# Splitting the group 0 expert-output load into two transfers and combining group 0 in two halves on the Vector engine

A Trainium2 kernel in raw Bass, reviewed for correctness before it was run.

## The reference

~~~python
import numpy as np
import jax
import jax.numpy as jnp
def _softmax(x, axis=-1):
    return jax.nn.softmax(x, axis=axis)
def _gelu(x):
    return jax.nn.gelu(x, approximate=True)
def _silu(x):
    return jax.nn.silu(x)
def _sigmoid(x):
    return jax.nn.sigmoid(x)
def _layernorm(x, axis=-1, eps=1e-05):
    m = jnp.mean(x, axis=axis, keepdims=True)
    v = jnp.var(x, axis=axis, keepdims=True)
    return (x - m) / jnp.sqrt(v + eps)
def _scatter_add(tgt, idx, src, axis=0):
    return tgt.at[idx].add(src)
def _segment_sum(src, seg, n):
    return jax.ops.segment_sum(src, seg, n)
kernel_name = 'mk_macaron_d1_jaxref_r8_1b28fb'
def setup_inputs(seed: int=0):
    np.random.seed(seed)
    _w = jnp.asarray
    def _L0_attn_setup():
        import jax, jax.numpy as jnp
        import numpy as np
        from jax import lax
        D_MODEL = 128
        D_STATE = 128
        D_CONV = 4
        EXPAND = 2
        HEADDIM = 64
        D_INNER = EXPAND * D_MODEL
        NHEADS = D_INNER // HEADDIM
        CONV_DIM = D_INNER + 2 * D_STATE
        D_IN_PROJ = 2 * D_INNER + 2 * D_STATE + NHEADS
        B_SZ, L_SEQ = (4, 256)
        EPS = 1e-05
        def _mamba_block(x, in_proj_w, conv_w, conv_b, dt_bias, A_log, D, norm_w, out_proj_w, ln_w, ln_b):
            b, l, _ = x.shape
            zxbcdt = jnp.einsum('bld,ed->ble', x, in_proj_w)
            z = zxbcdt[..., :D_INNER]
            xBC = zxbcdt[..., D_INNER:D_INNER + CONV_DIM]
            dt = jax.nn.softplus(zxbcdt[..., D_INNER + CONV_DIM:] + dt_bias)
            xBC_t = xBC.transpose(0, 2, 1)
            conv = lax.conv_general_dilated(xBC_t, conv_w[:, None, :], (1,), [(D_CONV - 1, 0)], feature_group_count=CONV_DIM, dimension_numbers=('NCW', 'OIW', 'NCW'))
            xBC = jax.nn.silu(conv + conv_b[:, None]).transpose(0, 2, 1)
            x_ssm = xBC[..., :D_INNER].reshape(b, l, NHEADS, HEADDIM)
            Bm = xBC[..., D_INNER:D_INNER + D_STATE]
            Cm = xBC[..., D_INNER + D_STATE:]
            A = -jnp.exp(A_log)
            dA = jnp.exp(dt * A)
            def step(h, inp):
                dA_t, x_t, B_t, C_t, dt_t = inp
                dBx = dt_t[:, :, None, None] * x_t[..., None] * B_t[:, None, None, :]
                h = h * dA_t[:, :, None, None] + dBx
                y = jnp.einsum('bhpn,bn->bhp', h, C_t)
                return (h, y)
            h0 = jnp.zeros((b, NHEADS, HEADDIM, D_STATE), dtype=x.dtype)
            inputs = (dA.transpose(1, 0, 2), x_ssm.transpose(1, 0, 2, 3), Bm.transpose(1, 0, 2), Cm.transpose(1, 0, 2), dt.transpose(1, 0, 2))
            _, ys = lax.scan(step, h0, inputs)
            y = ys.transpose(1, 0, 2, 3) + D[None, None, :, None] * x_ssm
            y = y.reshape(b, l, D_INNER)
            y = y * jax.nn.silu(z)
            y = y * lax.rsqrt(jnp.mean(y * y, axis=-1, keepdims=True) + EPS) * norm_w
            y = jnp.einsum('bld,ed->ble', y, out_proj_w) + x
            mu = jnp.mean(y, axis=-1, keepdims=True)
            var = jnp.mean((y - mu) ** 2, axis=-1, keepdims=True)
            return (y - mu) * lax.rsqrt(var + EPS) * ln_w + ln_b
        key = jax.random.key(seed)
        ks = jax.random.split(key, 10)
        x = jax.random.normal(ks[0], (B_SZ, L_SEQ, D_MODEL), dtype=jnp.float32)
        in_proj_w = jax.random.normal(ks[1], (D_IN_PROJ, D_MODEL), dtype=jnp.float32) * 0.02
        conv_w = jax.random.normal(ks[2], (CONV_DIM, D_CONV), dtype=jnp.float32) * 0.2
        conv_b = jax.random.normal(ks[3], (CONV_DIM,), dtype=jnp.float32) * 0.02
        dt_bias = jax.random.normal(ks[4], (NHEADS,), dtype=jnp.float32) * 0.5
        A_log = jnp.log(jax.random.uniform(ks[5], (NHEADS,), minval=1.0, maxval=16.0, dtype=jnp.float32))
        D = 1.0 + 0.1 * jax.random.normal(ks[6], (NHEADS,), dtype=jnp.float32)
        norm_w = jnp.ones((D_INNER,), dtype=jnp.float32)
        out_proj_w = jax.random.normal(ks[7], (D_MODEL, D_INNER), dtype=jnp.float32) * 0.02
        ln_w = jnp.ones((D_MODEL,), dtype=jnp.float32)
        ln_b = jnp.zeros((D_MODEL,), dtype=jnp.float32)
        return {'x': x, 'in_proj_w': in_proj_w, 'conv_w': conv_w, 'conv_b': conv_b, 'dt_bias': dt_bias, 'A_log': A_log, 'D': D, 'norm_w': norm_w, 'out_proj_w': out_proj_w, 'ln_w': ln_w, 'ln_b': ln_b}
    _L0_attn_in = _L0_attn_setup()
    def _L0_ffn_setup():
        import jax, jax.numpy as jnp
        import numpy as np
        TOP_K = 2
        def _moe(x, Wr, br, W1, b1, W2, b2):
            B, S, D = x.shape
            E = Wr.shape[1]
            xt = x.reshape(-1, D)
            logits = xt @ Wr + br
            top_vals, top_idx = jax.lax.top_k(logits, TOP_K)
            mask = jnp.zeros_like(logits, dtype=bool).at[jnp.arange(xt.shape[0])[:, None], top_idx].set(True)
            sparse_logits = jnp.where(mask, logits, -jnp.inf)
            gate = jax.nn.softmax(sparse_logits, axis=-1)
            h = jax.nn.relu(jnp.einsum('td,edh->teh', xt, W1) + b1)
            y = jnp.einsum('teh,ehd->ted', h, W2) + b2
            out = jnp.einsum('ted,te->td', y, gate)
            return out.reshape(B, S, D)
        key = jax.random.key(seed)
        ks = jax.random.split(key, 5)
        B, S, D, E, H = (2, 256, 128, 8, 512)
        scale = 1.0 / np.sqrt(D)
        return {'x': jax.random.normal(ks[0], (B, S, D), dtype=jnp.float32), 'Wr': jax.random.normal(ks[1], (D, E), dtype=jnp.float32) * scale, 'br': jnp.zeros((E,), dtype=jnp.float32), 'W1': jax.random.normal(ks[2], (E, D, H), dtype=jnp.float32) * scale, 'b1': jnp.zeros((E, H), dtype=jnp.float32), 'W2': jax.random.normal(ks[3], (E, H, D), dtype=jnp.float32) * (1.0 / np.sqrt(H)), 'b2': jnp.zeros((E, D), dtype=jnp.float32)}
    _L0_ffn_in = _L0_ffn_setup()
    _d = {'L0_attn_x': _L0_attn_in['x'], 'L0_attn_in_proj_w': _L0_attn_in['in_proj_w'], 'L0_attn_conv_w': _L0_attn_in['conv_w'], 'L0_attn_conv_b': _L0_attn_in['conv_b'], 'L0_attn_dt_bias': _L0_attn_in['dt_bias'], 'L0_attn_A_log': _L0_attn_in['A_log'], 'L0_attn_D': _L0_attn_in['D'], 'L0_attn_norm_w': _L0_attn_in['norm_w'], 'L0_attn_out_proj_w': _L0_attn_in['out_proj_w'], 'L0_attn_ln_w': _L0_attn_in['ln_w'], 'L0_attn_ln_b': _L0_attn_in['ln_b'], 'L0_ffn_Wr': _L0_ffn_in['Wr'], 'L0_ffn_br': _L0_ffn_in['br'], 'L0_ffn_W1': _L0_ffn_in['W1'], 'L0_ffn_b1': _L0_ffn_in['b1'], 'L0_ffn_W2': _L0_ffn_in['W2'], 'L0_ffn_b2': _L0_ffn_in['b2']}
    _x0 = _d['L0_attn_x']
    _d['L0_attn_x'] = jax.random.normal(jax.random.fold_in(jax.random.key(seed), 1), (4, 512, 128), dtype=_x0.dtype)
    del _x0
    return _d
def reference(L0_attn_x, L0_attn_in_proj_w, L0_attn_conv_w, L0_attn_conv_b, L0_attn_dt_bias, L0_attn_A_log, L0_attn_D, L0_attn_norm_w, L0_attn_out_proj_w, L0_attn_ln_w, L0_attn_ln_b, L0_ffn_Wr, L0_ffn_br, L0_ffn_W1, L0_ffn_b1, L0_ffn_W2, L0_ffn_b2):
    def _L0_attn_ref(x, in_proj_w, conv_w, conv_b, dt_bias, A_log, D, norm_w, out_proj_w, ln_w, ln_b):
        import jax, jax.numpy as jnp
        import numpy as np
        from jax import lax
        D_MODEL = 128
        D_STATE = 128
        D_CONV = 4
        EXPAND = 2
        HEADDIM = 64
        D_INNER = EXPAND * D_MODEL
        NHEADS = D_INNER // HEADDIM
        CONV_DIM = D_INNER + 2 * D_STATE
        D_IN_PROJ = 2 * D_INNER + 2 * D_STATE + NHEADS
        B_SZ, L_SEQ = (4, 256)
        EPS = 1e-05
        def _mamba_block(x, in_proj_w, conv_w, conv_b, dt_bias, A_log, D, norm_w, out_proj_w, ln_w, ln_b):
            b, l, _ = x.shape
            zxbcdt = jnp.einsum('bld,ed->ble', x, in_proj_w)
            z = zxbcdt[..., :D_INNER]
            xBC = zxbcdt[..., D_INNER:D_INNER + CONV_DIM]
            dt = jax.nn.softplus(zxbcdt[..., D_INNER + CONV_DIM:] + dt_bias)
            xBC_t = xBC.transpose(0, 2, 1)
            conv = lax.conv_general_dilated(xBC_t, conv_w[:, None, :], (1,), [(D_CONV - 1, 0)], feature_group_count=CONV_DIM, dimension_numbers=('NCW', 'OIW', 'NCW'))
            xBC = jax.nn.silu(conv + conv_b[:, None]).transpose(0, 2, 1)
            x_ssm = xBC[..., :D_INNER].reshape(b, l, NHEADS, HEADDIM)
            Bm = xBC[..., D_INNER:D_INNER + D_STATE]
            Cm = xBC[..., D_INNER + D_STATE:]
            A = -jnp.exp(A_log)
            dA = jnp.exp(dt * A)
            def step(h, inp):
                dA_t, x_t, B_t, C_t, dt_t = inp
                dBx = dt_t[:, :, None, None] * x_t[..., None] * B_t[:, None, None, :]
                h = h * dA_t[:, :, None, None] + dBx
                y = jnp.einsum('bhpn,bn->bhp', h, C_t)
                return (h, y)
            h0 = jnp.zeros((b, NHEADS, HEADDIM, D_STATE), dtype=x.dtype)
            inputs = (dA.transpose(1, 0, 2), x_ssm.transpose(1, 0, 2, 3), Bm.transpose(1, 0, 2), Cm.transpose(1, 0, 2), dt.transpose(1, 0, 2))
            _, ys = lax.scan(step, h0, inputs)
            y = ys.transpose(1, 0, 2, 3) + D[None, None, :, None] * x_ssm
            y = y.reshape(b, l, D_INNER)
            y = y * jax.nn.silu(z)
            y = y * lax.rsqrt(jnp.mean(y * y, axis=-1, keepdims=True) + EPS) * norm_w
            y = jnp.einsum('bld,ed->ble', y, out_proj_w) + x
            mu = jnp.mean(y, axis=-1, keepdims=True)
            var = jnp.mean((y - mu) ** 2, axis=-1, keepdims=True)
            return (y - mu) * lax.rsqrt(var + EPS) * ln_w + ln_b
        return _mamba_block(x, in_proj_w, conv_w, conv_b, dt_bias, A_log, D, norm_w, out_proj_w, ln_w, ln_b)
    def _L0_ffn_ref(x, Wr, br, W1, b1, W2, b2):
        import jax, jax.numpy as jnp
        import numpy as np
        TOP_K = 2
        def _moe(x, Wr, br, W1, b1, W2, b2):
            B, S, D = x.shape
            E = Wr.shape[1]
            xt = x.reshape(-1, D)
            logits = xt @ Wr + br
            top_vals, top_idx = jax.lax.top_k(logits, TOP_K)
            mask = jnp.zeros_like(logits, dtype=bool).at[jnp.arange(xt.shape[0])[:, None], top_idx].set(True)
            sparse_logits = jnp.where(mask, logits, -jnp.inf)
            gate = jax.nn.softmax(sparse_logits, axis=-1)
            h = jax.nn.relu(jnp.einsum('td,edh->teh', xt, W1) + b1)
            y = jnp.einsum('teh,ehd->ted', h, W2) + b2
            out = jnp.einsum('ted,te->td', y, gate)
            return out.reshape(B, S, D)
        return _moe(x, Wr, br, W1, b1, W2, b2)
    x = L0_attn_x
    x = x + 0.5 * _L0_ffn_ref(_layernorm(x, axis=-1), L0_ffn_Wr, L0_ffn_br, L0_ffn_W1, L0_ffn_b1, L0_ffn_W2, L0_ffn_b2)
    x = x + _L0_attn_ref(_layernorm(x, axis=-1), L0_attn_in_proj_w, L0_attn_conv_w, L0_attn_conv_b, L0_attn_dt_bias, L0_attn_A_log, L0_attn_D, L0_attn_norm_w, L0_attn_out_proj_w, L0_attn_ln_w, L0_attn_ln_b)
    x = x + 0.5 * _L0_ffn_ref(_layernorm(x, axis=-1), L0_ffn_Wr, L0_ffn_br, L0_ffn_W1, L0_ffn_b1, L0_ffn_W2, L0_ffn_b2)
    return x
_drawn_inputs = setup_inputs
def setup_inputs(seed=0):
    import zlib
    import numpy as np
    out = dict(_drawn_inputs(seed))
    spreads = {'L0_attn_norm_w': (1.0, 0.2),
     'L0_attn_ln_w': (1.0, 0.2),
     'L0_attn_ln_b': (0.0, 0.1),
     'L0_ffn_br': (0.0, 0.1),
     'L0_ffn_b1': (0.0, 0.1),
     'L0_ffn_b2': (0.0, 0.1)}
    factors = {'L0_attn_dt_bias': 8.0, 'L0_attn_A_log': 8.0, 'L0_attn_D': 4.097}
    for name, (base, spread) in spreads.items():
        noise = np.random.default_rng([zlib.crc32(name.encode()), seed]).standard_normal(out[name].shape)
        drawn = base * np.exp(spread * noise) if base else spread * noise
        out[name] = jnp.asarray(drawn.astype(out[name].dtype))
    for name, factor in factors.items():
        out[name] = (out[name] * factor).astype(out[name].dtype)
    return out
~~~

## The kernel before

This version passed the check below.

Parts that the change does not touch are left out, as marked.

~~~python
import concourse.bass as bass
from concourse import mybir
from contextlib import ExitStack
F32 = mybir.dt.float32
F16 = mybir.dt.float16
BF16 = mybir.dt.bfloat16
I32 = mybir.dt.int32
U32 = mybir.dt.uint32
ALU = mybir.AluOpType
ACT = mybir.ActivationFunctionType
AX = mybir.AxisListType
ds = bass.ds
P = 128
BATCH, SEQ, D = 4, 512, 128
TOK = BATCH * SEQ
NT = TOK // P
NC = SEQ // P
NE, HID, KTOP = 8, 512, 2
HC = HID // P
NG = KTOP * NT
SLOT_TILES = NG + NE - 1
TRIO = 3
SLOTS = KTOP * TOK
DENSE = SLOTS // P
XG_RING, YS_RING = 8, 12
W1W = HID + HC
W2W = HC * D + 1
INNER, STATE, HEADS, HD, TAPS = 256, 128, 4, 64, 4
CONV = INNER + 2 * STATE
IC = INNER // P
VECS = NE * HC + CONV // P + IC + NE
EPS = 1e-5
LEAST_DECAY = -100.0
RSQRT_SEED = float(0x5F3759DF)
ROUND_TO_P = 1.5 * 2.0 ** 30
MID_PAIR = SLOTS // 2
ROOT_INNER = 16.0
assert ROOT_INNER ** 2 == INNER
Z0, DT0, X0 = 0, INNER, INNER + HEADS
WCOLS = 2 * INNER + 2 * STATE + HEADS
class Steps:
    def __init__(self, engine, sem):
        self.engine, self.sem, self.n = engine, sem, 0
    def done(self, instruction):
        instruction.then_inc(self.sem, 1)
        self.n += 1
    def settle(self):
        self.engine.wait_ge(self.sem, self.n)
    def link(self, instruction):
        self.done(instruction)
        self.settle()
BLOCKS = (2, 3, 0, 1, 4, 5)
def beyond(i, n):
    return not (isinstance(i, int) and i < n)
ARRIVALS = [(t,) for t in range(6)] + [(t, t + 1) for t in range(6, DENSE, 2)]
ARRIVAL_STEP = [t - 2 for t in range(6)] + [4, 5] + [(4 * p + 1) // 3 for p in range(5, DENSE // 2)]
GROUP_OF = [g for g, tiles in enumerate(ARRIVALS) for _ in tiles]
LEAVES = [(t, t + 1) for t in range(0, DENSE - 4, 2)] + [(t,) for t in range(DENSE - 4, DENSE)]
FINAL = ((0, 4), (4, 8), (8, 12), (12, 14), (14, 16))
FIRST_ROW = 5
TURN_AT = (1, 2, 5, 3, 4)
LEAVE_STEP = [tiles[-1] + NE for tiles in LEAVES]
def arrivals_at(step):
    return [g for g, at in enumerate(ARRIVAL_STEP) if at == step]
def leaves_at(step):
    return [m for m, at in enumerate(LEAVE_STEP) if at == step]
def ring_uses(u, ring):
    return len(range(u, DENSE, ring))
def row(tensor, t):
    return tensor[:, ds(t, 1), :].rearrange("p a c -> p (a c)")
def macaron_block(nc, x, in_proj_w, conv_w, conv_b, dt_bias, A_log, D_skip, norm_w, out_proj_w,
                  ln_w, ln_b, Wr, br, W1, b1, W2, b2, out):
    ctx = ExitStack()
    with ctx:
        def sb(name, shape, dt=F32):
            return ctx.enter_context(nc.sbuf_tensor(name, shape, dt))
        def sem(name):
            return ctx.enter_context(nc.semaphore(name))
        X = sb("X", [P, NT, D])
        XN = sb("XN", [P, NT, D])
        XNT = sb("XNT", [P, TOK])
# ... lines 82 to 89 left out
        WT = sb("WT", [P, WCOLS])
# ... lines 91 to 159 left out
        XG = sb("XG", [P, XG_RING, D])
# ... lines 161 to 163 left out
        H = [sb(f"H{u}", [P, HC, P]) for u in range(TRIO)]
        YT_all = sb("YT_all", [P, SLOTS + P])
        YS = sb("YS", [P, YS_RING, D])
        Y = YT_all[:, 0:SLOTS].rearrange("p (t k d) -> p t k d", k=KTOP, t=NT)
        Y1, Y2 = Y[:, :, 0, :], Y[:, :, 1, :]
        halves = YT_all[:, 0:SLOTS].rearrange("p (k t d) -> p k t d", k=KTOP, t=NT)
        dtr = sb("dtr", [P, NT, HEADS])
# ... lines 171 to 186 left out
        S = sb("S", [P, INNER])
# ... lines 188 to 192 left out
        O = sb("O", [P, NT, D + 1])
        res, fin = halves[:, 0, :, :], halves[:, 1, :, :]
        PS = [ctx.enter_context(nc.psum_tensor(f"PS{i}", [P, 512], F32)) for i in range(8)]
        xn_dram = nc.dram_tensor("xn_rows", [TOK, D], F32, kind="Internal").ap()
        y_dram = nc.dram_tensor("y_rows", [SLOTS, D], F32, kind="Internal").ap()
# ... lines 198 to 210 left out
        s_wrm = sem("s_wrm")
        s_wrc = sem("s_wrc")
        s_var0 = sem("s_var0")
        s_root0 = sem("s_root0")
        s_root1 = sem("s_root1")
        s_root2 = sem("s_root2")
        s_root3 = sem("s_root3")
        s_var2 = sem("s_var2")
        s_var3 = sem("s_var3")
        s_nmu = sem("s_nmu")
        s_scaled = sem("s_scaled")
        s_added = sem("s_added")
        s_rs = sem("s_rs")
        s_xn = [sem("s_xn_dve"), sem("s_xn_act")]
        s_xnd = sem("s_xnd")
        s_lnT = sem("s_lnT")
        s_xnt = sem("s_xnt")
        s_small = sem("s_small")
        s_gd = sem("s_gd")
        s_ge = sem("s_ge")
        s_picks = sem("s_picks")
        s_cnt = sem("s_cnt")
        s_ob = sem("s_ob")
        s_bf = sem("s_bf")
        s_wide = sem("s_wide")
        s_oa = sem("s_oa")
        s_idp = sem("s_idp")
        s_te = sem("s_te")
        s_rows = sem("s_rows")
        s_start = sem("s_start")
        s_gath = [sem(f"s_gath{u}") for u in range(XG_RING)]
        s_sc = [sem(f"s_sc{u}") for u in range(YS_RING)]
        s_xt = sem("s_xt")
        s_xtc = sem("s_xtc")
        s_w1 = sem("s_w1")
        s_w2 = sem("s_w2")
        s_issued = sem("s_issued")
        s_upa = sem("s_upa")
        s_upb = sem("s_upb")
        s_ra = sem("s_ra")
        s_rb = sem("s_rb")
        s_y = sem("s_y")
        s_ytw = sem("s_ytw")
        s_yo = sem("s_yo")
        s_ysc = sem("s_ysc")
        s_yl = [sem(f"s_yl{g}") for g in range(BATCH)]
        s_gated = sem("s_gated")
        s_comb = sem("s_comb")
        s_comb_pool = sem("s_comb_pool")
        s_out = sem("s_out")
        s_sp = sem("s_sp")
        s_spe = sem("s_spe")
        s_la = sem("s_la")
        s_dec = sem("s_dec")
        s_dece = sem("s_dece")
        s_proj = sem("s_proj")
        s_tap = sem("s_tap")
        s_cv = sem("s_cv")
        s_silu = sem("s_silu")
        s_table = sem("s_table")
        s_segr = sem("s_segr")
        s_tr = sem("s_tr")
        s_trb = sem("s_trb")
        s_seg = sem("s_seg")
        s_bt = sem("s_bt")
        s_es = sem("s_es")
        s_xd = sem("s_xd")
        s_xe = sem("s_xe")
        s_gmm = sem("s_gmm")
        s_mix = sem("s_mix")
        s_yp = sem("s_yp")
        s_u = sem("s_u")
        s_S = sem("s_S")
        s_kept = sem("s_kept")
        s_yt = sem("s_yt")
        s_yT = sem("s_yT")
        s_y2 = sem("s_y2")
        s_sq = sem("s_sq")
        s_sqs = sem("s_sqs")
        s_o = sem("s_o")
        s_oc = sem("s_oc")
        s_lnb = sem("s_lnb")
        block = ctx.enter_context(nc.Block())
        xf = x.rearrange("b s d -> (b s) d").rearrange("(t p) d -> p t d", p=P)
        of = out.rearrange("b s d -> (b s) d").rearrange("(t p) d -> p t d", p=P)
        N_CONST = 10
        QUARTER = NG // 4
        PARTS = (1, 2, 0, 3)
        LOGIT_BANK = (2, 2, 1, 0)
        NORM_BANK = ((3, 4, 5, 6), (3, 4, 5, 3))
        TURN_BANK = (0, 5, 6, 7, 3)
        LAST_BANK = (1, 2, 4, 0, 0)
        EARLIER = NT - NC
        N_PARAMS = 13 + 2 * IC
        WR, PARAMS, WEIGHTS = 16 * 2, 16 * N_PARAMS, 16 * (1 + NE)
        def wait_xn(engine, g):
            if g in (1, 2):
                engine.wait_ge(s_xn[1], NT + g * NC)
            else:
                engine.wait_ge(s_xn[0], NC * (1 if g == 0 else 2))
        def load_outputs(engine, layer, groups):
            for u in range(YS_RING):
                engine.wait_ge(s_sc[u], 16 * ring_uses(u, YS_RING) * (layer + 1))
            rows = y_dram.rearrange("(p t k) d -> p t k d", t=NT, k=KTOP)
            for g in groups:
                tiles = slice(g * NC, (g + 1) * NC)
                engine.dma_start(Y[:, tiles, :, :].rearrange("p t k d -> p (t k d)"),
                                 rows[:, tiles, :, :].rearrange("p t k d -> p (t k d)")).then_inc(s_yl[g], 16)
        @block.sync
        def _(sp_):
            for g in range(BATCH):
                sp_.dma_start(X[:, g * NC:(g + 1) * NC, :], xf[:, g * NC:(g + 1) * NC, :]).then_inc(s_x[g], 16)
            params = [
                (vec_rows[0:NE * HC, :], b1.rearrange("e (c p) -> (e c) p", p=P)),
                (in_rows[:, 0:2, :], in_proj_w[0:INNER, :].rearrange("(c p) d -> p c d", p=P)),
                (in_rows[:, 2:6, :], in_proj_w[INNER:INNER + CONV, :].rearrange("(c p) d -> p c d", p=P)),
                (in_rows_dt[:], in_proj_w[INNER + CONV:INNER + CONV + HEADS, :]),
                (out_rows[:], out_proj_w),
                (cw[:], conv_w.rearrange("(c p) k -> p c k", p=P)),
                (vec_rows[NE * HC:NE * HC + TAPS, :], conv_b.rearrange("(c p) -> c p", p=P)),
                (vec_rows[NE * HC + TAPS:NE * HC + TAPS + IC, :], norm_w.rearrange("(c p) -> c p", p=P)),
                (vec_rows[NE * HC + TAPS + IC:VECS, :], b2),
                (dtb[:], dt_bias.partition_broadcast(P)), (alog[:], A_log.partition_broadcast(P)),
                (lnw[:], ln_w.partition_broadcast(P)), (lnb[:], ln_b.partition_broadcast(P)),
            ]
            params += [(Dch[k * HD:(k + 1) * HD, c:c + 1], D_skip[2 * c + k:2 * c + k + 1].partition_broadcast(HD))
                       for c in range(IC) for k in range(2)]
            assert len(params) == N_PARAMS
            for dst, src in params:
                sp_.dma_start(dst, src).then_inc(s_par, 16)
            for dst, src in (
                (W1S[:, :, 0:HID], W1.rearrange("e d h -> d e h")),
                *((W2S[:, e, 0:HC * D].rearrange("p (c d) -> p c d", c=HC), W2[e].rearrange("(c p) d -> p c d", p=P))
                  for e in range(NE)),
            ):
                sp_.dma_start(dst, src).then_inc(s_w, 16)
            for layer in range(2):
                load_outputs(sp_, layer, range(BATCH))
            for g in range(BATCH):
                if g < BATCH - 1:
                    sp_.wait_ge(s_comb, 2 + g + 1)
                else:
                    sp_.wait_ge(s_comb_pool, 4)
                sp_.dma_start(of[:, g * NC:(g + 1) * NC, :], X[:, g * NC:(g + 1) * NC, :]).then_inc(s_out, 16)
            sp_.wait_ge(s_out, 16 * BATCH)
        def project_bank(n, m):
            return PS[2 + m] if n == 0 and m >= TAPS else PS[m % 2]
        def projected(n, m):
            return (1, 2, 5, 6, 3, 4)[m] if n == 0 else n * 6 + m + 1
        def heads(ap):
            return ap.rearrange("p (h d) -> p h d", h=HEADS)
        def by_chunk(k, q):
            return (decay[:, k, ds(q, 1), :].rearrange("p a h -> p (a h)").unsqueeze(2)
                    .broadcast_to([P, HEADS, HD]))
        @block.gpsimd
        def _(pool):
# ... lines 367 to 370 left out
            st.done(g.memset(centre[:], -1.0 / D))
            st.settle()
            g.affine_select(out=ident[:], in_=ident[:], compare_op=ALU.not_equal, fill=1.0, base=0,
                            pattern=[[-1, P]], channel_multiplier=1).then_inc(s_const, 1)
# ... lines 375 to 381 left out
            st.done(g.memset(ones_bf[:], 1.0))
            st.settle()
            g.affine_select(out=upto[:], in_=upto[:], compare_op=ALU.is_ge, fill=0.0, base=0,
                            pattern=[[1, P]], channel_multiplier=-1).then_inc(s_const, 1)
# ... lines 386 to 403 left out
            def experts(layer):
                pool.wait_ge(s_xnd, 16 * BATCH * (layer + 1))
                for i in range(DENSE):
# ... lines 407 to 412 left out
                    g.indirect_dma_start(out=XG[:, u, :], out_offset=None, in_=xn_dram,
                                         in_offset=bass.IndirectOffsetOnAxis(ap=rows_in[:, i:i + 1], axis=0),
                                         engine_sem=s_issued
                                         ).then_inc(s_gath[u], 16)
                for m, tiles in enumerate(LEAVES):
                    for i in tiles:
                        u = i % YS_RING
                        if i == tiles[0] or (m % 2 and i < DENSE // 2):
                            pool.wait_ge(s_ysc, layer * len(LEAVES) + m + 1)
                        transfer_written(len(tiles) > 1)
                        g.indirect_dma_start(out=y_dram, in_=YS[:, u, :], in_offset=None,
                                             out_offset=bass.IndirectOffsetOnAxis(ap=rows_out[:, i:i + 1], axis=0),
                                             engine_sem=s_issued
                                             ).then_inc(s_sc[u], 16)
            def add_output(k, g_, gated):
                xb = X[:, g_ * NC:(g_ + 1) * NC, :]
                pool.wait_ge(s_gated, gated)
                return g.tensor_tensor(xb, xb, (Y1, Y2)[k][:, g_ * NC:(g_ + 1) * NC, :], ALU.add)
            def root(out, square, least, lo, hi):
                st.link(g.tensor_scalar(rv[:, lo:hi], square, least, None, ALU.add))
                return g.tensor_tensor(out[:, lo:hi], rv[:, lo:hi], minus_half[:, lo:hi], ALU.pow)
            def root0(k):
                lo, hi = k * NC, (k + 1) * NC
                pool.wait_ge(s_var0, hi)
                root(rs, mv[:, lo:hi, 1], EPS, lo, hi).then_inc(s_root0, 1)
            def join_first():
# ... lines 439 to 444 left out
                root0(1)
                pool.wait_ge(s_comb, 2)
                add_output(1, 3, 5).then_inc(s_comb_pool, 1)
                root0(2)
# ... lines 449 to 452 left out
            def mixer():
# ... lines 454 to 492 left out
                def add_normed(k):
                    xb = X[:, k * NC:(k + 1) * NC, :]
                    pool.wait_ge(s_lnb, BATCH)
                    st.settle()
                    g.tensor_tensor(xb, xb, fin[:, k * NC:(k + 1) * NC, :], ALU.add).then_inc(s_added, 1)
                for k in range(BATCH):
# ... lines 499 to 552 left out
        def _(pe):
# ... lines 554 to 561 left out
            def small(n, g, bank, rhs, width):
                pe.wait_ge(s_xnt, BATCH * n + g + 1)
                for t in range(g * NC, (g + 1) * NC):
                    last = mm(bank[:, t * width:(t + 1) * width], XNT[:, t * P:(t + 1) * P], rhs, start=True, stop=True)
                return last
            def logits(n, g):
                last = small(n, g, PS[LOGIT_BANK[g]], WrC[:], NE)
                if g:
                    last.then_inc(s_small, 1)
            def turn_last(k):
                lo, hi = FINAL[k]
                if k < BATCH - 1:
                    pe.wait_ge(s_added, k + 1)
                else:
                    pe.wait_ge(s_xf, hi - EARLIER)
                if k == 0:
# ... lines 578 to 616 left out
            def time_project(besides):
                pe.wait_ge(s_yl[0], 16)
                keep_busy(26)
                for k in range(BATCH):
# ... lines 621 to 718 left out
            def mixer():
                def project(n, m):
# ... lines 721 to 725 left out
                    elif beyond(n, 1):
                        pe.wait_ge(s_silu, n * 6 - 1 + m)
                    w0 = X0 + k * P if k < TAPS else Z0 + (k - TAPS) * P
                    mm(project_bank(n, m)[:], WT[:, w0:w0 + P], XNT[:, ds(n * SEQ, SEQ)], start=True,
                       stop=True).then_inc(s_proj, 1)
# ... lines 731 to 736 left out
                def batch(b, last_batch=False):
                    first = isinstance(b, int) and b == 0
                    def s1(c):
                        q = b * NC + c
                        tile = slice(c * P, (c + 1) * P)
                        if c == 0:
                            pe.wait_ge(s_silu, 6 if first else b * 6 + TAPS)
                        if c >= 2:
                            pe.wait_ge(s_xe, b * (NC - 1) + (c - 1))
                        elif not first:
                            if c:
                                pe.wait_ge(s_xd, q - 1)
                            else:
                                pe.wait_ge(s_xe, b * (NC - 1))
                        bank = PS[2 + c % 2]
# ... lines 752 to 763 left out
                    def s2(c):
                        q = b * NC + c
                        tile = slice(c * P, (c + 1) * P)
                        u = c % 2
                        if not (first and c == 0):
# ... lines 769 to 862 left out
        def _(act):
            A = nc.scalar.activation
            st = Steps(act, s_act)
            def apply(n, tiles):
                for t in tiles:
                    A(XN[:, t, :], X[:, t, :], ACT.Identity, bias=shift[:, t:t + 1],
                      scale=rs[:, t:t + 1]).then_inc(s_xn[1], 1)
# ... lines 870 to 929 left out
            def weights():
# ... lines 931 to 940 left out
                st.done(A(expA[:], alog[:], ACT.Exp))
                st.settle()
                st.done(A(WoT[:, 0, :], PS[5][:, 0:P], ACT.Copy, scale=nw[:, 0:1]))
                st.settle()
                A(WoT[:, 1, :], PS[5][:, P:2 * P], ACT.Copy, scale=nw[:, 1:2]).then_inc(s_w1s, 1)
            def experts(layer):
# ... lines 947 to 949 left out
                for part in (k for k in PARTS if k):
                    own = slice(part * QUARTER, (part + 1) * QUARTER)
                    A(b_wide[:, own, :], b_f[:, own].unsqueeze(2).broadcast_to([P, QUARTER, P]),
                      ACT.Copy).then_inc(s_wide, 1)
# ... lines 954 to 975 left out
                def copy_out(m):
                    act.wait_ge(s_yo, L0 + m + 1)
                    tiles = LEAVES[m]
                    for i in tiles:
                        u = i % YS_RING
                        if layer * DENSE + i >= YS_RING:
                            act.wait_ge(s_sc[u], 16 * (layer * ring_uses(u, YS_RING) + i // YS_RING))
                    u, n = tiles[0] % YS_RING, len(tiles)
                    A(YS[:, u:u + n, :].rearrange("p t d -> p (t d)"), PS[6][:, 0:n * P],
                      ACT.Copy).then_inc(s_ysc, 1)
# ... lines 986 to 997 left out
            def gated(layer, g, k):
                act.wait_ge(s_yl[g], 16 * (layer + 1))
                Yk = (Y1, Y2)[k]
                for t in range(g * NC, (g + 1) * NC):
                    last = A(Yk[:, t, :], Yk[:, t, :], ACT.Copy, scale=gate[:, k, t:t + 1])
# ... lines 1003 to 1005 left out
            def mixer():
# ... lines 1007 to 1013 left out
                def silu(n, m):
                    if m < TAPS:
# ... lines 1016 to 1018 left out
                        A(conv[BLOCKS[m]][:], acc[m][:], ACT.Silu).then_inc(s_silu, 1)
                    else:
                        act.wait_ge(s_proj, projected(n, m))
                        A(gz[:, m - TAPS, ds(n * NC, NC), :].rearrange("p c t -> p (c t)"), project_bank(n, m)[:],
# ... lines 1023 to 1114 left out
        def _(dve):
            v = nc.vector
            st = Steps(dve, s_dve)
            side = Steps(dve, s_side)
            def rsqrt(r, val, tmp, besides=None):
                k = 0
                def link(instruction):
                    nonlocal k
                    st.done(instruction)
                    if besides:
                        besides(k)
                        k += 1
                    st.settle()
                link(v.tensor_scalar(r.bitcast(I32), val.bitcast(I32), -0.5, RSQRT_SEED, ALU.mult, ALU.add))
                for _ in range(3):
                    link(v.tensor_tensor(tmp, r, r, ALU.mult))
                    link(v.scalar_tensor_tensor(out=tmp, in0=tmp, scalar=-0.5, in1=val, op0=ALU.mult, op1=ALU.mult))
                    link(v.scalar_tensor_tensor(out=r, in0=tmp, scalar=1.5, in1=r, op0=ALU.add, op1=ALU.mult))
            def in_turn(action, tiles):
                return lambda k: action(tiles[k]) if k < len(tiles) else None
            def statistics(src, t):
                side.done(v.bn_stats(stats[:, t, :], src[:, t, :]))
            def scales(lo, hi, besides=None):
                side.settle()
                for t in range(lo, hi):
                    st.done(v.bn_aggr(mv[:, t, :], stats[:, t, :]))
                st.settle()
                st.link(v.tensor_scalar(rv[:, lo:hi], mv[:, lo:hi, 1], EPS, None, ALU.add))
                rsqrt(rs[:, lo:hi], rv[:, lo:hi], rt[:, lo:hi], besides)
            def input_statistics(k):
                if k:
                    dve.wait_ge(s_comb_pool, k)
                else:
                    dve.wait_ge(s_comb, 1)
                for t in range(k * NC, (k + 1) * NC):
                    statistics(X, t)
                side.settle()
                for t in range(k * NC, (k + 1) * NC):
                    v.bn_aggr(mv[:, t, :], stats[:, t, :]).then_inc(s_var0, 1)
# ... lines 1154 to 1162 left out
            def parameters():
                dve.wait_ge(s_par, PARAMS)
                dve.wait_ge(s_w1s, 1)
                for c in range(IC):
                    st.done(v.tensor_scalar(diagD[:, c, :], ident[:], Dch[:, c:c + 1], None, ALU.mult))
                st.settle()
            def logits(ready, bank, lo, hi):
                dve.wait_ge(s_small, ready)
# ... lines 1171 to 1175 left out
            def best(t):
                side.done(v.max(top[:, t, :], lg[:, t, :]))
            def which(lo, hi):
                side.settle()
                for t in range(lo, hi):
                    st.done(v.max_index(topi[:, t, :], top[:, t, :], lg[:, t, :]))
# ... lines 1182 to 1184 left out
            def route(layer):
                v.tensor_tensor(gd[:], top[:, :, 1], top[:, :, 0], ALU.subtract).then_inc(s_gd, 1)
                st.settle()
                st.link(v.tensor_copy(topf[:], topi[:, :, 0:KTOP]))
                for k in range(KTOP):
                    st.done(v.tensor_tensor(pick[:, k, :, :], iota_e[:].unsqueeze(2).broadcast_to([P, NE, NT]),
                                            topf[:, :, k].unsqueeze(1).broadcast_to([P, NE, NT]), ALU.is_equal))
                st.settle()
                v.tensor_tensor(picks_bf[:].rearrange("p (e t) -> p e t", e=NE), pick[:, 0, :, :], pick[:, 1, :, :],
                                ALU.add).then_inc(s_picks, 1)
# ... lines 1195 to 1199 left out
                for k in range(KTOP):
                    st.done(v.tensor_tensor(slot_pick[:, k, :, :], pick[:, k, :, :], slot_all[:], ALU.mult))
                st.settle()
                st.link(v.tensor_reduce(slot[:], slot_pick[:].rearrange("p k e t -> p k t e"), AX.X, ALU.add))
                slots = slot[:].rearrange("p k t -> p (k t)")
                st.link(v.tensor_scalar(slot_r[:], slots, -(P - 1) / 2, ROUND_TO_P, ALU.add, ALU.add))
                st.done(v.tensor_scalar(a_f[:], slot_r[:], ROUND_TO_P, 1.0 / P, ALU.subtract, ALU.mult))
                v.scalar_tensor_tensor(out=b_f[:], in0=slot_r[:], scalar=ROUND_TO_P, in1=slots,
                                       op0=ALU.subtract, op1=ALU.subtract).then_inc(s_bf, 1)
                st.settle()
                dve.wait_ge(s_bf, layer + 1)
                dve.wait_ge(s_iota, 1)
# ... lines 1212 to 1216 left out
                for part in PARTS:
                    own = slice(part * QUARTER, (part + 1) * QUARTER)
                    if part:
                        dve.wait_ge(s_wide, 3 * layer + part)
                        wide = b_wide[:, own, :]
                    else:
                        wide = b_f[:, own].unsqueeze(2).broadcast_to([P, QUARTER, P])
                    v.tensor_tensor(onehot_b[:, own, :], iota_n[:].unsqueeze(1).broadcast_to([P, QUARTER, P]), wide,
# ... lines 1225 to 1252 left out
                dve.wait_ge(s_w, WEIGHTS)
                dve.wait_ge(s_te, layer + 1)
                dve.wait_ge(s_w1s, 1)
                def copy_xt(g):
                    dve.wait_ge(s_xt, G0 + g + 1)
                    lo, n = ARRIVALS[g][0], len(ARRIVALS[g])
                    v.tensor_copy(XT_all[:, lo * P:(lo + n) * P],
                                  PS[0][:, 0:n * P]).then_inc(s_xtc, 1)
                def relu(j):
                    w = j % TRIO
                    dve.wait_ge(s_upa, B0 + j + 1)
                    dve.wait_ge(s_w1, B0 + j + 1)
                    if B0 + j >= TRIO:
                        dve.wait_ge(s_y, B0 + j - TRIO + 1)
                    for c in range(2):
                        last = v.tensor_scalar(H[w][:, c, :], PS[2 + j % 2][:, c * P:(c + 1) * P],
                                               W1B[w][:, HID + c:HID + c + 1], 0.0, ALU.add, ALU.max)
                    last.then_inc(s_ra, 1)
                def add_bias(j):
                    w = j % TRIO
                    start = dve.value_load(start_i[0:1, j:j + 1], min_val=0, max_val=SLOTS)
                    dve.wait_ge(s_y, B0 + j + 1)
                    if B0 + j:
                        dve.wait_ge(s_ytw, B0 + j)
                    v.tensor_scalar(YT_all[:, ds(start, P)], PS[1 + 6 * (j % 2)][:, 0:P], W2B[w][:, HC * D:W2W], None,
                                    ALU.add).then_inc(s_ytw, 1)
                def second_weights_of(j):
                    w = j % TRIO
                    e = dve.value_load(te_i[0:1, j:j + 1], min_val=0, max_val=NE - 1)
                    if B0 + j >= TRIO:
                        dve.wait_ge(s_y, B0 + j - TRIO + 1)
                        dve.wait_ge(s_ytw, B0 + j - TRIO + 1)
                    v.tensor_copy(W2B[w][:], W2S[:, ds(e, 1), :].rearrange("p a d -> p (a d)")).then_inc(s_w2, 1)
                for j in range(TRIO):
                    second_weights_of(j)
                for step in range(-2, SLOT_TILES):
                    if 0 <= step + 1 < SLOT_TILES:
                        relu(step + 1)
                    for g in arrivals_at(step):
                        copy_xt(g)
                    if step >= 0:
                        add_bias(step)
                        if step + TRIO < SLOT_TILES:
                            second_weights_of(step + TRIO)
            def combine(layer, g):
                first_choice(layer, g)
                side.settle()
                for t in range(g * NC, (g + 1) * NC):
                    last = add_choice(1, Y2, t)
                last.then_inc(s_comb, 1)
            def add_choice(k, Yk, t):
                return v.scalar_tensor_tensor(out=X[:, t, :], in0=Yk[:, t, :], scalar=gate[:, k, t:t + 1],
                                              in1=X[:, t, :], op0=ALU.mult, op1=ALU.add)
            def first_choice(layer, g):
                dve.wait_ge(s_yl[g], 16 * (layer + 1))
                for t in range(g * NC, (g + 1) * NC):
                    side.done(add_choice(0, Y1, t))
            def time_steps(besides):
                def link(instruction):
                    st.done(instruction)
                    besides()
                    st.settle()
                dve.wait_ge(s_small, 4)
                st.link(v.tensor_tensor(dtr[:], PS[2][:, 0:NT * HEADS].rearrange("p (t h) -> p t h", h=HEADS),
                                        dtb[:].unsqueeze(1).broadcast_to([P, NT, HEADS]), ALU.add))
                v.scalar_tensor_tensor(out=sp[0][:], in0=dtr[:], scalar=-1.0, in1=dtr[:], op0=ALU.mult,
                                       op1=ALU.max).then_inc(s_sp, 1)
                dve.wait_ge(s_spe, 1)
                e, z, z2, p = sp[1][:], sp[2][:], sp[3][:], sp[4][:]
                st.link(v.tensor_scalar(z2, e, 2.0, None, ALU.add))
                st.link(v.reciprocal(z, z2))
                st.link(v.tensor_tensor(z, z, e, ALU.mult))
                st.link(v.tensor_tensor(z2, z, z, ALU.mult))
                st.link(v.tensor_scalar(p, z2, 1.0 / 17, None, ALU.mult))
                for k in (15, 13, 11, 9, 7, 5, 3):
                    link(v.scalar_tensor_tensor(out=p, in0=p, scalar=1.0 / k, in1=z2, op0=ALU.add, op1=ALU.mult))
                st.link(v.scalar_tensor_tensor(out=p, in0=p, scalar=1.0, in1=z, op0=ALU.add, op1=ALU.mult))
                st.link(v.tensor_scalar(z, dtr[:], 0.0, None, ALU.max))
                st.link(v.scalar_tensor_tensor(out=dt[:], in0=p, scalar=2.0, in1=z, op0=ALU.mult, op1=ALU.add))
                dve.wait_ge(s_w1s, 1)
                st.link(v.tensor_tensor(la[:], dt[:], expA[:].unsqueeze(1).broadcast_to([P, NT, HEADS]), ALU.mult))
                v.tensor_scalar(la[:], la[:], -1.0, LEAST_DECAY, ALU.mult, ALU.max).then_inc(s_la, 1)
            def residual(k):
                dve.wait_ge(s_root1, k + 1)
                for t in range(*FINAL[k]):
                    side.done(v.scalar_tensor_tensor(out=res[:, t, :], in0=O[:, t, 0:D], scalar=rs1[:, t:t + 1],
                                                     in1=XN[:, t, :], op0=ALU.mult, op1=ALU.add))
            def inner_statistics(k):
                side.settle()
                for t in range(*FINAL[k]):
                    side.done(v.bn_stats(stats2[:, t, :], res[:, t, :]))
                side.settle()
                for t in range(*FINAL[k]):
                    v.bn_aggr(mv2[:, t, :], stats2[:, t, :]).then_inc(s_var2, 1)
# ... lines 1347 to 1351 left out
            def weigh(k):
                dve.wait_ge(s_var2, FINAL[k][1])
                for t in range(*FINAL[k]):
                    side.done(v.scalar_tensor_tensor(out=fin[:, t, :], in0=res[:, t, :], scalar=mv2[:, t, 0:1],
                                                     in1=lnw[:], op0=ALU.subtract, op1=ALU.mult))
            def add_normed(k):
                side.settle()
                dve.wait_ge(s_root2, k + 1)
                dve.wait_ge(s_lnb, BATCH)
# ... lines 1361 to 1363 left out
            def outer_statistics(k):
                if k < BATCH - 1:
                    dve.wait_ge(s_added, k + 1)
                else:
                    dve.wait_ge(s_xf, FINAL[k][1] - EARLIER)
                for t in range(*FINAL[k]):
                    statistics(X, t)
                side.settle()
                for t in range(*FINAL[k]):
                    v.bn_aggr(mv[:, t, :], stats[:, t, :]).then_inc(s_var3, 1)
# ... lines 1374 to 1404 left out
            def mixer():
                def by_head(tensor, q):
                    return row(tensor, q).unsqueeze(2).broadcast_to([P, HEADS, HD])
                def tap(n, m, j):
                    back = TAPS - 1 - j
                    if j == 0:
                        dve.wait_ge(s_tap, n * TAPS + (m + 1))
                    else:
                        side.settle()
                    last = v.scalar_tensor_tensor(out=acc[m][:, back:SEQ], in0=PS[m % 2][:, 0:SEQ - back],
                                                  scalar=cw[:, BLOCKS[m], j:j + 1], in1=acc[m][:, back:SEQ],
                                                  op0=ALU.mult, op1=ALU.add)
                    if j < TAPS - 2:
                        side.done(last)
                    else:
                        last.then_inc(s_cv, 1)
                def taps(n, m):
                    for j in range(TAPS - 1):
                        tap(n, m, j)
                def batch(b, last_batch=False):
# ... lines 1425 to 1446 left out
                    def d2(c, between):
# ... lines 1448 to 1455 left out
                        if c < NC - 1:
                            dve.wait_ge(s_u, b * (NC - 1) + (c + 1))
                            if c:
                                dve.wait_ge(s_kept, b * (NC - 2) + c)
                                v.tensor_tensor(S[:], S_kept[:], PS[7][:, INNER:2 * INNER], ALU.add).then_inc(s_S, 1)
                            else:
                                v.tensor_copy(S[:], PS[7][:, INNER:2 * INNER]).then_inc(s_S, 1)
                        if not (first and c < 2):
                            dve.wait_ge(s_yT, q - 1)
                        if c:
                            st.settle()
                            v.tensor_tensor(yt[u][:], yi[:], PS[6][:, 0:INNER], ALU.add).then_inc(s_yt, 1)
                        else:
                            v.tensor_copy(yt[u][:], PS[6][:, 0:INNER]).then_inc(s_yt, 1)
                        between(2)
# ... lines 1471 to 1480 left out
                    for c in range(NC):
# ... lines 1482 to 1487 left out
                        elif (b, c) == (3, 1):
                            negative_mean(1)
                        d2(c, (lambda k: None) if last_batch or c == NC - 1 else (lambda k: tap(b + 1, c, k)))
                        if c and c < NC - 1:
                            d3(c - 1)
# ... lines 1493 to 1515 left out
                rest = list(range(TAPS - 1))
                time_steps(lambda: tap(0, 3, rest.pop(0)) if rest else None)
                assert not rest
                for b in range(BATCH):
# ... lines 1520 to 1540 left out
            first_choice(0, 3)
            side.settle()
            dve.sem_inc(s_comb, 1)
            norm(0)
            input_statistics(1)
# ... lines 1546 to 1554 left out
_INS = ["L0_attn_x", "L0_attn_in_proj_w", "L0_attn_conv_w", "L0_attn_conv_b", "L0_attn_dt_bias", "L0_attn_A_log",
        "L0_attn_D", "L0_attn_norm_w", "L0_attn_out_proj_w", "L0_attn_ln_w", "L0_attn_ln_b", "L0_ffn_Wr", "L0_ffn_br",
        "L0_ffn_W1", "L0_ffn_b1", "L0_ffn_W2", "L0_ffn_b2"]
def kernel(**inputs):
# ... lines 1559 to 1564 left out
    for name in _INS:
        a = _np.ascontiguousarray(inputs[name])
        arrays[f"in_{name}"] = a
        args.append(nc.dram_tensor(f"in_{name}", a.shape, _mybir.dt.from_np(a.dtype), kind="ExternalInput").ap())
    out = nc.dram_tensor("out_x", (BATCH, SEQ, D), F32, kind="ExternalOutput").ap()
    macaron_block(nc, *args, out)
    r = _run(nc, [arrays], core_ids=[0])
    return r.results[0]["out_x"]
~~~

## The change

After each expert layer, the sync queue reloads the scattered expert rows into `Y`, one transfer per batch group, and the Vector engine adds the two gated choices of group 0 to `X`. Group 0 is first on the critical path, so its transfer is cut into tiles 0–1, signalled on a new semaphore `s_yh`, and tiles 2–3, signalled on `s_yl[0]`. `combine` for group 0 starts on the first two tiles as soon as they land, while the other two are still in flight. It still raises `s_comb` once, on the last tile.

~~~diff
--- before.py
+++ after.py
@@ -252,8 +252,9 @@
         s_y = sem("s_y")
         s_ytw = sem("s_ytw")
         s_yo = sem("s_yo")
         s_ysc = sem("s_ysc")
+        s_yh = sem("s_yh")
         s_yl = [sem(f"s_yl{g}") for g in range(BATCH)]
         s_gated = sem("s_gated")
         s_comb = sem("s_comb")
         s_comb_pool = sem("s_comb_pool")
@@ -312,11 +313,13 @@
             for u in range(YS_RING):
                 engine.wait_ge(s_sc[u], 16 * ring_uses(u, YS_RING) * (layer + 1))
             rows = y_dram.rearrange("(p t k) d -> p t k d", t=NT, k=KTOP)
             for g in groups:
-                tiles = slice(g * NC, (g + 1) * NC)
-                engine.dma_start(Y[:, tiles, :, :].rearrange("p t k d -> p (t k d)"),
-                                 rows[:, tiles, :, :].rearrange("p t k d -> p (t k d)")).then_inc(s_yl[g], 16)
+                for h in range(2 if g == 0 else 1):
+                    tiles = slice(g * NC + 2 * h, g * NC + 2) if g == 0 and h == 0 else slice(g * NC + 2 * h, (g + 1) * NC)
+                    engine.dma_start(Y[:, tiles, :, :].rearrange("p t k d -> p (t k d)"),
+                                     rows[:, tiles, :, :].rearrange("p t k d -> p (t k d)")).then_inc(
+                                         s_yh if g == 0 and h == 0 else s_yl[g], 16)
         @block.sync
         def _(sp_):
             for g in range(BATCH):
                 sp_.dma_start(X[:, g * NC:(g + 1) * NC, :], xf[:, g * NC:(g + 1) * NC, :]).then_inc(s_x[g], 16)
@@ -1294,8 +1297,21 @@
                         add_bias(step)
                         if step + TRIO < SLOT_TILES:
                             second_weights_of(step + TRIO)
             def combine(layer, g):
+                if g == 0:
+                    for h in range(2):
+                        dve.wait_ge((s_yh, s_yl[0])[h], 16 * (layer + 1))
+                        for t in range(2 * h, 2 * h + 2):
+                            side.done(add_choice(0, Y1, t))
+                        side.settle()
+                        for t in range(2 * h, 2 * h + 2):
+                            last = add_choice(1, Y2, t)
+                            if t < NC - 1:
+                                side.done(last)
+                    side.settle()
+                    last.then_inc(s_comb, 1)
+                    return
                 first_choice(layer, g)
                 side.settle()
                 for t in range(g * NC, (g + 1) * NC):
                     last = add_choice(1, Y2, t)
~~~

## The check

The check is the build for the chip, then a run in the instruction-level simulator with its race detector on. The run must end, and the outputs must be finite and agree with the reference within bounds. The ways it can end:

A. it passes
B. a data race: two accesses to the same memory (SBUF, PSUM or DRAM) that nothing orders, a PSUM bank conflict among them
C. a semaphore race: a wait that different increments can meet, or an increment or clear that is not ordered with a wait and can change what the wait sees
D. deadlock or hang: instructions wait on each other for ever, whether the build finds the cycle, the simulator stops, or the run times out
E. NaN or inf turns up in an output or on the way
F. wrong values: finite, but they differ from the reference by more than the check allows
G. a read of memory that was never written or still holds another tile's data, or an access out of bounds
H. the build refuses the kernel: no space, an operand or instruction that the hardware rules do not allow, or a check of the builder such as low-precision accumulation
I. the chip stops the program with an error

## The review, before the run

**Coverage of the split load.** For `g == 0` the slices are `slice(0, 2)` for h=0 and `slice(2, 4)` for h=1. For g = 1, 2, 3 only h=0 runs and gives `slice(4g, 4g+4)`, as before. All sixteen tiles are loaded once. In `Y` each tile is 256 contiguous floats per partition, so the `(t k d)` flattening holds on both sides and the two destinations are disjoint.

**Readers of group 0 that wait only on `s_yl[0]`: least trust.** `s_yl[0]` now covers tiles 2–3 only, so any reader of tiles 0–1 must also wait on `s_yh`.
- `first_choice(layer, g)` and `gated(layer, g, k)` still wait only on `s_yl[g]`, and would race if called with g=0. Their call sites are partly hidden.
- The counts point away from that. In layer 0, `input_statistics(0)` waits `s_comb` 1 and groups 1–3 wait `s_comb_pool` 1–3. `add_output(1, 3, 5)` needs the fifth gated piece: two each for groups 1 and 2, and one for group 3.
- In layer 1, `sp_.wait_ge(s_comb, 2 + g + 1)` covers g = 0–2 and `s_comb_pool` 4 covers group 3.
- Group 0 therefore goes through `combine` in both layers, and the new branch waits on both semaphores.
- `time_project` waits `s_yl[0]` before `keep_busy(26)`. That is a pacing wait. The second transfer is issued after the same `s_sc` waits, so any ordering it implied remains.

**Semaphore counts.** `s_yh` gets 16 per layer from one transfer and is waited at 16 and 32. `s_yl[0]` likewise. The halves never share a semaphore, so neither wait can be met by the other's partial increments. The layer 1 transfer is issued only after the layer 1 scatters, which lie downstream of the layer 0 `s_yh` wait, so no wait sees a later layer's increment.

**`s_side` bookkeeping.** h=0 makes two first-choice increments, settles, then two second-choice increments. h=1 makes two, settles, then one for t=2. That is seven `done` calls and seven increments. Tile 3 is excluded by `if t < NC - 1`, so it carries only `s_comb`. The last `side.settle()` waits for increments already issued and cannot block.

**`last.then_inc(s_comb, 1)` after a wait.** `last` is the t=3 instruction. The update is attached to that instruction although a wait was emitted in between. The handle still names the instruction, so `s_comb` rises when t=3 completes. The old code also relied on the last instruction's increment to cover the earlier tiles in Vector order. There is still one `s_comb` increment per call, so every `s_comb` threshold holds.

**Read-after-write on `X`.** The second choice of a tile reads `X` written by the first choice of that tile, and `side.settle()` lies between them in each half. The halves touch different tiles.

**Reuse of `YT_all`.** `res` overlays `Y` tiles 0–7. `residual` and `add_bias` write on the Vector engine, after its own waits and reads of group 0. The layer 1 loads still wait on every `s_sc` slot first, so Tensor reads of `YT_all` are finished.

**`y_dram` reuse.** Layer 1 scatters must follow the layer 0 read by the `s_yh` transfer. The Vector engine waits for it, and the chain through normalisation and routing to the Pool queue carries that order.

**Resources and numerics.** There is one more semaphore, and the visible list is below the 256 on the core, of which some are reserved. Each transfer spans 128 partitions with 2 KiB runs. Per-tile arithmetic and order are unchanged: choice 0, then choice 1. No PSUM bank is touched.

Chances: A 0.90, B 0.04, C 0.015, D 0.01, E 0.003, F 0.01, G 0.007, H 0.013, I 0.002.
Forecast: A.

## The result

The version passed the check.

## An earlier try

An earlier version of this change failed with a semaphore race:

~~~text
SemaphoreRace: DVE (I-8709) waits for semaphore $180 s_yl0 >= 16, which can be met by SP (I-94) (incremented it to 16) and also by SP (I-95) (incremented it to 32): on hardware the wait may pass after either.
~~~

From that version to this one:

~~~diff
--- before.py
+++ after.py
@@ -247,18 +247,19 @@
         s_issued = sem("s_issued")
         s_upa = sem("s_upa")
         s_upb = sem("s_upb")
         s_ra = sem("s_ra")
         s_rb = sem("s_rb")
         s_y = sem("s_y")
         s_ytw = sem("s_ytw")
         s_yo = sem("s_yo")
         s_ysc = sem("s_ysc")
+        s_yh = sem("s_yh")
         s_yl = [sem(f"s_yl{g}") for g in range(BATCH)]
         s_gated = sem("s_gated")
         s_comb = sem("s_comb")
         s_comb_pool = sem("s_comb_pool")
         s_out = sem("s_out")
         s_sp = sem("s_sp")
         s_spe = sem("s_spe")
         s_la = sem("s_la")
         s_dec = sem("s_dec")
@@ -310,19 +311,20 @@
                 engine.wait_ge(s_xn[0], NC * (1 if g == 0 else 2))
         def load_outputs(engine, layer, groups):
             for u in range(YS_RING):
                 engine.wait_ge(s_sc[u], 16 * ring_uses(u, YS_RING) * (layer + 1))
             rows = y_dram.rearrange("(p t k) d -> p t k d", t=NT, k=KTOP)
             for g in groups:
                 for h in range(2 if g == 0 else 1):
                     tiles = slice(g * NC + 2 * h, g * NC + 2) if g == 0 and h == 0 else slice(g * NC + 2 * h, (g + 1) * NC)
                     engine.dma_start(Y[:, tiles, :, :].rearrange("p t k d -> p (t k d)"),
-                                     rows[:, tiles, :, :].rearrange("p t k d -> p (t k d)")).then_inc(s_yl[g], 16)
+                                     rows[:, tiles, :, :].rearrange("p t k d -> p (t k d)")).then_inc(
+                                         s_yh if g == 0 and h == 0 else s_yl[g], 16)
         @block.sync
         def _(sp_):
             for g in range(BATCH):
                 sp_.dma_start(X[:, g * NC:(g + 1) * NC, :], xf[:, g * NC:(g + 1) * NC, :]).then_inc(s_x[g], 16)
             params = [
                 (vec_rows[0:NE * HC, :], b1.rearrange("e (c p) -> (e c) p", p=P)),
                 (in_rows[:, 0:2, :], in_proj_w[0:INNER, :].rearrange("(c p) d -> p c d", p=P)),
                 (in_rows[:, 2:6, :], in_proj_w[INNER:INNER + CONV, :].rearrange("(c p) d -> p c d", p=P)),
                 (in_rows_dt[:], in_proj_w[INNER + CONV:INNER + CONV + HEADS, :]),
@@ -1292,19 +1294,19 @@
                     for g in arrivals_at(step):
                         copy_xt(g)
                     if step >= 0:
                         add_bias(step)
                         if step + TRIO < SLOT_TILES:
                             second_weights_of(step + TRIO)
             def combine(layer, g):
                 if g == 0:
                     for h in range(2):
-                        dve.wait_ge(s_yl[0], 32 * layer + 16 * (h + 1))
+                        dve.wait_ge((s_yh, s_yl[0])[h], 16 * (layer + 1))
                         for t in range(2 * h, 2 * h + 2):
                             side.done(add_choice(0, Y1, t))
                         side.settle()
                         for t in range(2 * h, 2 * h + 2):
                             last = add_choice(1, Y2, t)
                             if t < NC - 1:
                                 side.done(last)
                     side.settle()
                     last.then_inc(s_comb, 1)
~~~

## Which parts matter

Each of these was run through the same check:

- the change without its part at lines 316 to 318 (from `tiles = slice(g * NC, (g + 1) * NC)`) of the kernel before: deadlocked ("DeadlockException: Deadlock detected! / simulate(): machine quiescent with 62 timeline(s) still parked — deadlock: /   core 0 I-104: parked on SemWait { wait: SyncWait { sync_type: semaphore, id: 155, ant_name: Some("s_sc0"), wait_mode: sem_ge_imm, wait_value: Some(96), wait_reg: None }, receive_overhead_ns: 0 }")
- the change without its part at lines 1298 to 1298 (from `first_choice(layer, g)`) of the kernel before: passed the check

## Why

**Two transfers, two semaphores.** This place decided the matter. The earlier try let both halves of group 0 raise `s_yl[0]` and made the Vector engine wait `32 * layer + 16 * (h + 1)`. For layer 0 and h=0 that is 16.

The tool reported that `s_yl0 >= 16` "can be met by SP (I-94) (incremented it to 16) and also by SP (I-95) (incremented it to 32)". Nothing separates the two transfers, so a count of 16 does not say which has landed.

The Trainium skill's page "DMA: Bandwidth & Descriptors" gives the mechanism. A transfer's 16 comes from up to 16 engines that finish independently, so two transfers in flight on one semaphore can fill each other's count.

The passing version selects `s_yh if g == 0 and h == 0 else s_yl[g]` and waits on `(s_yh, s_yl[0])[h]` for `16 * (layer + 1)`. Each semaphore gains 16 per layer from one transfer, so 16 and 32 each have one source.

**The layer 1 increments.** The same waits would be ambiguous if a layer 1 transfer could start before the layer 0 wait had passed. `load_outputs` prevents this. Its second call first waits `s_sc[u]` for `16 * ring_uses(u, YS_RING) * (layer + 1)`, which for slot 0 is 16 × 3 × 2 = 96. The layer 1 scatters that raise it lie downstream of layer 0's combine.

**The new wait must have its producer.** The run without the new loader lines shows this. On the sync queue, the layer 0 loads come first, then the layer 1 wait on `s_sc0`. On the Vector queue, layer 0's `combine` for group 0 comes before the work that leads to layer 1's scatters on the Pool queue.

Without the loader lines nothing raises `s_yh`, so the Vector engine stays in that `combine`. The scatters are then not issued, and sync stays parked at `wait_value: Some(96)`. The printed text names only the sync waiter; the Vector wait is inferred from the code. The run also shows that the new branch of `combine` is really reached.

**Order inside `combine`.** In each half, `side.settle()` stands between the first and second choice of a tile, so `X` is read after it was written. The `settle` in h=1 counts all earlier `side` increments, so tiles 0 and 1 are complete before tile 2's second choice starts.

Tile 3's instruction alone carries `s_comb`, through `if t < NC - 1`. It is still one increment per call. With `dve.sem_inc(s_comb, 1)` after layer 0, the counts reach 2 before layer 1, and sync's `2 + g + 1` then holds. Raising `s_comb` once per half would have shifted every threshold (not run).

**What the evidence does not settle.** With the old `combine` kept, the check also passed. There tiles 0–1 are read after a wait on `s_yl[0]` alone, which counts only the second transfer. So the `s_yh` wait is not what the check demanded.

A likely reason is that both transfers span 128 partitions on one queue. They then use the same 16 engines, and by the same page each engine's increment lands after its earlier writes. No run shows that the simulator reasons this way. No time was shown either, so the gain from splitting is open.

## On a chip

The final `side.settle()` stands after tile 3's instruction in the queue, so `s_comb` on tile 3 covers tile 2's write only if Vector instructions complete in order; the old code relied on the same thing, and no chip run is shown. The one-semaphore-per-transfer form agrees with the DMA page cited above, which reports stale data on trn2 when two transfers in flight shared a semaphore. Whether the split saves time on a chip rests on nothing shown.

## The review in hindsight

The forecast was right. The step that decided it was: "The halves never share a semaphore, so neither wait can be met by the other's partial increments." The earlier try failed on exactly the shared form. The reading that group 0 goes through `combine` also held, for layer 0 at least: removing the loader part left `s_yh` without a producer, and the run deadlocked.

There is one real flaw. The review gave its least trust to readers that wait only on `s_yl[0]`, saying any reader of tiles 0–1 "must also wait on `s_yh`" and that `first_choice` and `gated` "would race if called with g=0". The run that keeps the old `combine` does this with `first_choice`, and it passed.

The claim was made without asking what the second transfer's full count implies about the first, when both are issued in order on one queue and both span 128 partitions. The point on `y_dram` reuse, "The Vector engine waits for it", is true of the version reviewed; in the run with the old `combine` no one waits on `s_yh`, and the check passed there too. The explicit wait is still the form that does not lean on how transfers spread over engines.

## What to carry to other kernels

When one transfer is split in two and the pieces are waited for separately, give each piece its own semaphore, or show that the two are never in flight together, as when the second cannot be issued before the first wait has passed. A shared counter with thresholds 16 and 32 was reported as a semaphore race. Change the producer and the wait together: a wait on a new semaphore that no transfer raises deadlocked, and the printed waiter was the sync queue, parked on `s_sc0` rather than on the new semaphore. A pass with a wait left out does not show what orders the accesses, so find that order before relying on it.
